# A change to a kernel

A Trainium2 kernel in raw Bass. Each change is traced through the code before it is run; then its result is given, and at the end why.

## The inputs

From the reference program:

~~~python
kernel_name = 'mk_adj_resnorm_d2_adj_r2_f394a6'
~~~

The reference program's inputs, by name, type and shape:

~~~text
x: float32 [8, 1024, 256]
adj: int32 [8, 1024, 1024]
L0_gnn_W: float32 [256, 256]
L0_gnn_b: float32 [256]
L0_gnn_attn: float32 [256, 256]
L1_gnn_attn_w: float32 [3, 512]
L1_gnn_attn_b: float32 [3]
L1_gnn_W1: float32 [3, 256, 1024]
L1_gnn_b1: float32 [3, 1024]
L1_gnn_W2: float32 [3, 1024, 256]
L1_gnn_b2: float32 [3, 256]
L1_gnn_g1: float32 [3, 256]
L1_gnn_beta1: float32 [3, 256]
L1_gnn_g2: float32 [3, 256]
L1_gnn_beta2: float32 [3, 256]
~~~

## The kernel

This version passes the check below. Parts that the changes do not touch are left out, as marked.

~~~python
from contextlib import ExitStack
import concourse.bass as bass
from concourse import mybir
P = 128
F32 = mybir.dt.float32
F32R = mybir.dt.float32r
BF16 = mybir.dt.bfloat16
I32 = mybir.dt.int32
ALU = mybir.AluOpType
ACT = mybir.ActivationFunctionType
KILO = 1024
MASKED = -1.0e30
# ... lines 13 to 15 left out
BANK = 512
# ... lines 17 to 20 left out
VS = 3
EARLY = 6
def shapes(x, w1):
    B, N, D = x.shape
    F = w1.shape[2]
    return B, N, D, F, N // P, D // P, F // P
def split_product(pe, out, hi_lo_left, hi_lo_right, start, stop):
    (left_hi, left_lo), (right_hi, right_lo) = hi_lo_left, hi_lo_right
    pe.matmul(out, left_hi, right_hi, start=start, stop=False)
    pe.matmul(out, left_lo, right_hi, start=False, stop=False)
    return pe.matmul(out, left_hi, right_lo, start=False, stop=stop)
def wait_alone(eng, passed, *waits):
    for sem, value in waits:
# ... lines 34 to 40 left out
class Memory:
    ALIGN = 32
    def __init__(self, nc, ctx, x, w1):
        B, N, D, _, NT, KD, _ = shapes(x, w1)
# ... lines 45 to 52 left out
        ctx.enter_context(nc.sbuf_tensor("arena", [P, (total + self.ALIGN) // 4], F32))
# ... lines 54 to 59 left out
        self.A = ctx.enter_context(nc.psum_tensor("A", [P, BANK // P, BANK], F32))
        self.PT = ctx.enter_context(nc.psum_tensor("PT", [P, N], F32))
        self.Y = ctx.enter_context(nc.psum_tensor("Y", [P, BANK // P, D], F32))
        self.G = [self.PT[:, i * BANK:(i + 1) * BANK] for i in range(2)]
# ... lines 64 to 80 left out
def first_stage(nc, ctx, mem, x, adj, W, bias, attn, aw0, x1_dram, mask_dram, w1, s_next_x):
    B, N, D, _, NT, KD, _ = shapes(x, w1)
# ... lines 83 to 85 left out
    TC = BANK // P
# ... lines 87 to 94 left out
    def sem(name):
        return ctx.enter_context(nc.semaphore("a_" + name))
# ... lines 97 to 110 left out
    half = sb("half", [P, 1])
    eps = sb("eps", [P, 1])
# ... lines 113 to 135 left out
    xo = sb("xo", [P, 2, D], F32, "rows at work")
    aw = sb("aw", [P, 2, D], F32, "rows at work")
    prod = sb("prod", [P, 2, D], F32, "rows at work")
    S = [mem.A[:, 2 * i:2 * i + 2, :].rearrange("p a n -> p (a n)") for i in range(2)]
    PT = mem.PT
# ... lines 141 to 143 left out
    s_half = sem("half")
# ... lines 145 to 191 left out
    def sync(sp, beside):
        def load_adj(b, k):
            sp.dma_start(adj_t[:, k % AR, :], adj[b, k * P:(k + 1) * P, :]).then_inc(s_adj[k % AR], 16)
        def load_xs(b, c):
            ts = slice(TC * c, TC * (c + 1))
# ... lines 197 to 355 left out
    def vector(dve, beside):
# ... lines 357 to 362 left out
        for n, (to, raw) in enumerate(((wn, w_in), (at, at_in))):
# ... lines 364 to 373 left out
        def folded_column(step, to, done):
            pair = mem.A[:, 2, 2 * KD * step:2 * KD * (step + 1)].rearrange("p (k i) -> p k i", i=2)
# ... lines 376 to 451 left out
        def norm(b, k, start):
# ... lines 453 to 528 left out
    def tensor(pe, beside, line_copied):
# ... lines 530 to 536 left out
        def fold(step, left, column, pairs):
            for k in range(KD):
                ks = slice(k * P, (k + 1) * P)
                for i in range(KD):
                    mm = split_product(pe, mem.A[:, step, k * D:(k + 1) * D], (left[0][:, i, ks], left[1][:, i, ks]),
                                       (wn[0][:, i, :], wn[1][:, i, :]), i == 0, i == KD - 1)
            mm.then_inc(s_fold, 1)
            pe.wait_ge(s_bias, 4 * step + 2)
            for k in range(KD):
                ks, at_k = slice(k * P, (k + 1) * P), 2 * (KD * step + k)
                for i in range(KD):
                    for part in range(2):
                        mm = pe.matmul(mem.A[:, 2, at_k:at_k + 2], column[part][:, i, ks], pairs[:, i, :],
                                       start=(i == 0 and part == 0), stop=(i == KD - 1 and part == 1))
            mm.then_inc(s_fold, 1)
        def project(b, par, p, start):
# ... lines 553 to 562 left out
            if part == 0:
                for q in range(TC):
                    mm = pe.transpose(out[:, q * P:(q + 1) * P], xs[:, TC * c + q, k * P:(k + 1) * P], ident[:, :])
            elif part == 1:
# ... lines 567 to 570 left out
                for i in range(KD):
                    mm = split_product(pe, out[:, :], (mid[0][:, i, os], mid[1][:, i, os]),
                                       (xT[par][0][:, i, cs], xT[par][1][:, i, cs]), i == 0, i == KD - 1)
            else:
# ... lines 575 to 577 left out
                for q in range(2):
                    ts = slice((2 * g + q) * P, (2 * g + q + 1) * P)
                    for i in range(KD):
                        mm = split_product(pe, out[:, q * D:(q + 1) * D], (xT[par][0][:, i, ts], xT[par][1][:, i, ts]),
                                           (wT[0][:, i, :], wT[1][:, i, :]), i == 0, i == KD - 1)
            mm.then_inc(s_mm, 1)
        def scores(b, par, j, start):
# ... lines 585 to 589 left out
            ts = slice(j * P, (j + 1) * P)
            for c in range(NC):
                cs = slice(c * BANK, (c + 1) * BANK)
                for k in range(KD):
                    mm = split_product(pe, S[j % 2][:, cs], (yT[par][0][:, k, ts], yT[par][1][:, k, ts]),
                                       (xT[par][0][:, k, cs], xT[par][1][:, k, cs]), k == 0, k == KD - 1)
            mm.then_inc(s_s, 1)
        def transpose_probs(b, j, start):
# ... lines 598 to 600 left out
            for g in range(2):
                if not start:
                    pe.wait_ge(s_tlo, 2 * n - 1 + g)
                for q in range(TC):
                    js = slice((TC * g + q) * P, (TC * g + q + 1) * P)
                    mm = pe.transpose(PT[:, js], t[j % 2][:, js], ident[:, :])
                mm.then_inc(s_tr, 1)
        def values(b, par, k, start):
# ... lines 609 to 618 left out
            for j in range(NT):
# ... lines 620 to 622 left out
                mm = pe.matmul(out[:, 0:D], hi[:, js], hn[par][1][:, j, :], start=False, stop=(j == NT - 1))
            mm.then_inc(s_pv, 1)
# ... lines 625 to 650 left out
    stage.tiles, stage.products, stage.quarter = B * NT, PJ, NC * KD
# ... lines 652 to 658 left out
def layer_buffers(nc, ctx, mem, x, w1, s_rows):
    B, N, D, F, NT, KD, KF = shapes(x, w1)
    L = Layers()
    def sb(name, shape, dt=F32, on="always"):
        return mem.place(name, shape, dt, on)
    def sem(name):
        return ctx.enter_context(nc.semaphore(name))
    LAYERS = w1.shape[0]
    DE = D + 2
    TC = BANK // P
    L.ident = mem.ident
    L.uv = mem.uv
    L.x = mem.x_rows
    L.A, L.G, L.Y, L.lines = mem.A, mem.G, mem.Y, mem.PT
    L.half = sb("half", [P, TC])
    L.minus = sb("minus", [P, TC])
    L.eps = sb("eps", [P, TC])
    L.ab = sb("ab", [P, LAYERS])
    L.ub = sb("ub", [P, 2, NT])
    L.vcol = sb("vcol", [P, NT])
    L.v8 = sb("v8", [P, VS, NT])
    L.v2 = sb("v2", [P, VS, NT])
    L.top = sb("top", [P, 2, NT])
    L.z = sb("z", [P, NT])
    L.small = sb("small", [P, 2, NT])
    L.m = sb("m", [P, NT])
    L.rcol = sb("rcol", [P, 2, NT])
    L.line = sb("line", [2 * NT, P])
    L.spare = sb("spare", [P, N], BF16)
    L.mask = [sb("mask0", [P, N], BF16)]
    mem.again("spare")
    L.early = sb("early", [P, TC, D])
    L.vrow = [sb("vrow0", [P, N], F32, "raw weights")]
    L.vrow.append(sb("vrow1", [P, N], F32, "xs"))
    L.mask += [sb(f"mask{i}", [P, N], BF16, "xs") for i in (1, 2)]
    L.t = sb("t", [P, NT, BANK], F32, "xT")
    L.rrow = sb("rrow", [P, 2, 2, BANK], F32, "weights")
    later = "adjacency and odd values"
    L.x_hi = [sb("x_hi0", [P, NT, DE], F32R, "even batch"), sb("x_hi1", [P, NT, DE], F32R, later)]
    L.x_lo = [sb("x_lo0", [P, NT, D], F32R, "even batch"), sb("x_lo1", [P, NT, D], F32R, later)]
    L.maskT = sb("maskT", [P, NT, BANK], BF16, "even batch")
    L.w = [sb(f"w{f}", [P, 4, D], F32R, "even batch" if f < EARLY else later) for f in range(KF)]
    L.x1 = sb("x1", [P, TC, D], F32, later)
    L.aw = sb("aw", [P, 2, D], F32, later)
    L.b1 = sb("b1", [P, LAYERS, KF], F32, later)
    L.g1 = sb("g1", [P, LAYERS, KD], F32, later)
    L.be1 = sb("be1", [P, LAYERS, KD], F32, later)
    L.b2 = sb("b2", [P, LAYERS, KD], F32, later)
    L.shift = sb("shift", [P, LAYERS, KD], F32, later)
    L.rinv = sb("rinv", [P, TC], F32, later)
    L.st = sb("st", [P, TC, 6], F32, later)
    L.mv = sb("mv", [P, TC, 2], F32, later)
    L.ve = sb("ve", [P, TC], F32, later)
    L.rstd = sb("rstd", [P, TC], F32, later)
    L.nm = sb("nm", [P, TC], F32, later)
    L.nmr = sb("nmr", [P, TC], F32, later)
    L.st2 = sb("st2", [P, TC, 6], F32, later)
    L.mv2 = sb("mv2", [P, TC, 2], F32, later)
    L.ve2 = sb("ve2", [P, TC], F32, later)
    L.rstd2 = sb("rstd2", [P, TC], F32, later)
    L.nm2 = sb("nm2", [P, TC], F32, later)
    L.nmr2 = sb("nmr2", [P, TC], F32, later)
    L.pT = [sb("pT_hi", [P, P_RING, BANK], F32R, "odd keys"), sb("pT_lo", [P, P_RING, BANK], F32R, "odd keys")]
    L.u = sb("u", [P, TC, D], F32, "odd keys")
    L.h = sb("h", [P, KD, BANK], F32, "rows at work")
    L.h_hi = sb("h_hi", [P, KD, BANK], F32R, "rows at work")
    L.h_lo = sb("h_lo", [P, KD, BANK], F32R, "rows at work")
    L.g = sb("g", [P, 2, BANK], F32, "probabilities transposed")
    L.g_hi = sb("g_hi", [P, G_RING, BANK], F32R, "probabilities transposed")
    L.g_lo = sb("g_lo", [P, G_RING, BANK], F32R, "probabilities transposed")
    L.xo = [sb("xo0", [P, TC, D], F32, "probabilities"), sb("xo1", [P, TC, D], F32, "odd keys")]
    L.prod = sb("prod", [P, 2, D], F32, "probabilities")
    L.g2 = sb("g2", [P, D], F32, "probabilities")
    L.be2 = sb("be2", [P, D], F32, "probabilities")
    L.s_consts = sem("consts")
    L.s_ones = sem("ones")
    L.s_columns = sem("columns")
    L.s_ab_in = sem("ab_in")
    L.s_shift = sem("shift")
    L.s_g2_in = sem("g2_in")
    L.s_aw_in = sem("aw_in")
    L.s_raw_in = sem("raw_in")
    L.s_raw_hi = sem("raw_hi")
    L.s_raw_lo = sem("raw_lo")
    L.s_split_out = sem("split_out")
    L.s_split_in = sem("split_in")
    L.s_x_hi = sem("x_hi")
    L.s_x_lo = sem("x_lo")
    L.s_vprep = sem("vprep")
    L.s_vlineT = sem("vlineT")
    L.s_vline = sem("vline")
    L.s_vline_out = sem("vline_out")
    L.s_vrow_in = [sem(f"vrow_in{i}") for i in range(2)]
    L.s_top = sem("top")
    L.s_cols = sem("cols")
    L.s_rlineT = sem("rlineT")
    L.s_rline = sem("rline")
    L.s_rline_out = sem("rline_out")
    L.s_rrow_in = [sem(f"rrow_in{i}") for i in range(2)]
    L.s_t = sem("t")
    L.s_tm = [sem(f"tm{i}") for i in range(4)]
    L.s_exp = sem("exp")
    L.s_lo = sem("lo")
    L.s_agg = sem("agg")
    L.s_rinv = sem("rinv")
    L.s_u = sem("u")
    L.s_st = sem("st")
    L.s_mv = sem("mv")
    L.s_rs = sem("rs")
    L.s_n1 = sem("n1")
    L.s_hT = sem("hT")
    L.s_h = sem("h")
    L.s_h_lo = sem("h_lo")
    L.s_ffn1 = sem("ffn1")
    L.s_gelu = sem("gelu")
    L.s_g_lo = sem("g_lo")
    L.s_ffn2 = sem("ffn2")
    L.s_st2 = sem("st2")
    L.s_mv2 = sem("mv2")
    L.s_rs2 = sem("rs2")
    L.s_n2 = sem("n2")
    L.s_scaled = sem("scaled")
    L.s_uv = sem("uv")
    L.s_xst = sem("xst")
    L.s_x1_in = sem("x1_in")
    L.s_fin = sem("fin")
# ... lines 785 to 790 stand in the diff
    L.s_maskT_out = [sem(f"maskT_out{i}") for i in range(2)]
    return L
class Engines:
# ... lines 794 to 798 left out
def graph_layers(nc, L, stage, x, rows, out, mask, turned, split, vline, rline, par):
    attn_w, attn_b, W1, b1, W2, b2, g1, be1, g2, be2 = par
    B, N, D, F, NT, KD, KF = shapes(x, W1)
    LAYERS = W1.shape[0]
    DE, TC = D + 2, BANK // P
    NCH = N // BANK
    C = B * NCH
    K = LAYERS * C
    NB = LAYERS * B
    HALF = NT // 2
    COLS = 7 * NCH
    SLOTS = stage.tiles
# ... lines 811 to 813 left out
    SPLIT_AT = {2 + 2 * f: f for f in range(KF)}
# ... lines 815 to 821 left out
    assert NCH == 2 and NT == NCH * TC and KF == NT and KD == 2
    mask_rows = mask.rearrange("t p n -> (t p) n")
    def layer_of(k):
        return k // C
    def new_layer(k):
        return k % C == 0
    def w1_part(part, f, i):
        return L.w[f][:, 1 - part, i * P:(i + 1) * P]
    def w2_part(part, f):
        return L.w[f][:, 3 - part, :]
    def split_at(k):
        f = k % C - 4
        return [f] if layer_of(k) < LAYERS - 1 and 0 <= f < KF else []
# ... lines 835 to 841 left out
    def sync(sp):
        def load_x(n):
# ... lines 844 to 847 left out
            if n >= B:
                sp.wait_ge(L.s_xst, 16 * (NCH * n + NCH - C))
# ... lines 850 to 854 left out
        def load_mask(r):
            if r >= NT * NB:
                return
            if r == 0:
                sp.wait_ge(L.s_split_out, 16 * KF)
# ... lines 860 to 866 left out
        def load_maskT(k, half):
# ... lines 868 to 871 left out
            else:
                for g in range(2 * half, 2 * half + 2):
                    sp.wait_ge(L.s_tm[g], 16 * k)
                sp.wait_ge(L.s_maskT_out[half], 16 * min(k, C))
            if k >= C:
                sp.dma_start(L.maskT[:, HALF * half:HALF * (half + 1), :], turned[k % C, half]).then_inc(L.s_maskT[half], 16)
                return
            r = BANK * (k % C)
            sp.dma_start_transpose(L.maskT[:, HALF * half:HALF * (half + 1), :],
                                   mask_rows[r:r + BANK, BANK * half:BANK * (half + 1)]).then_inc(L.s_maskT[half], 16)
        def store_maskT(k, half):
            sp.wait_ge(L.s_maskT[half], 16 * (k + 1))
            sp.dma_start(turned[k, half], L.maskT[:, HALF * half:HALF * (half + 1), :]).then_inc(L.s_maskT_out[half], 16)
# ... lines 885 to 900 left out
        def load_r(k):
            n, cs = k // 2, slice(k % 2 * BANK, (k % 2 + 1) * BANK)
# ... lines 903 to 913 left out
        def load_raw(layer, f):
            n = KF * layer + f
            if n > 0:
                sp.wait_ge(L.s_split_out, 16 * n)
            raw_weights(layer, f, L.x1 if layer > 0 else L.early, L.s_raw_in)
        def store_split(layer, f):
            sp.wait_ge(L.s_raw_lo, KF * layer + f + 1)
            sp.dma_start(split[layer, f], (L.x1 if layer > 0 else L.early)[:, :, :]).then_inc(L.s_split_out, 16)
        def load_split(layer, f):
            if f == 0:
                sp.wait_ge(L.s_split_out, 16 * KF * (layer + 1))
            if layer > 0:
                sp.wait_ge(L.s_ffn2, KF * (C * layer - 1) + f + 1)
# ... lines 927 to 931 left out
        def load_norm2(layer):
            if layer == 0:
                sp.wait_ge(stage.s_tr, 2 * SLOTS)
            else:
                sp.wait_ge(L.s_scaled, 2 * C * layer)
            sp.dma_start(L.g2[:, :], g2[layer].partition_broadcast(P)).then_inc(L.s_g2_in, 16)
            sp.dma_start(L.be2[:, :], be2[layer].partition_broadcast(P)).then_inc(L.s_g2_in, 16)
        def load_attention(layer):
            if layer > 1:
                sp.wait_ge(L.s_uv, 2 * TC * C * (layer - 1))
            for i in range(2):
                sp.dma_start(L.aw[:, i, :], attn_w[layer, i * D:(i + 1) * D].partition_broadcast(P)).then_inc(L.s_aw_in, 16)
        def load_x1(m):
            if m == K - C:
                sp.wait_ge(L.s_split_out, 16 * KF * LAYERS)
            else:
                sp.wait_ge(L.s_fin, m - (K - C))
            sp.dma_start(L.x1[:, :, :], rows[m - (K - C)]).then_inc(L.s_x1_in, 16)
        def store(m):
            xo = L.xo[m % 2]
            if layer_of(m) == LAYERS - 1:
                sp.wait_ge(L.s_out, TC * (m - (K - C) + 1))
                sp.dma_start(out[m - (K - C)], xo[:, :, :]).then_inc(L.s_xst, 16)
# ... lines 955 to 960 stand in the diff
                for dst, src in ((L.b1, b1), (L.g1, g1), (L.be1, be1), (L.b2, b2)):
                    for layer in range(LAYERS):
                        sp.dma_start(dst[:, layer, :], src[layer].rearrange("(k p) -> p k", p=P)).then_inc(L.s_columns, 16)
        def beside(slot):
# ... lines 965 to 988 left out
            if slot == LAST:
                for half in range(2):
                    load_maskT(0, half)
            if LAST < slot <= LAST + EARLY:
                load_split(0, slot - LAST - 1)
            if slot == LAST + 2:
                for half in range(2):
                    store_maskT(0, half)
# ... lines 997 to 1002 left out
        def rest():
# ... lines 1004 to 1007 left out
            for f in range(EARLY, KF):
# ... lines 1009 to 1013 left out
        def follow():
            for k in range(K + 2):
                tops = tops_of(k)
                if k % 2 == 0 and k < K - 2:
                    load_x(k // 2 + 1)
                if k == 0:
                    load_r(2)
# ... lines 1021 to 1027 stand in the diff
                for f in split_at(k):
                    load_raw(layer_of(k) + 1, f)
                for r in tops[:2]:
                    load_mask(r + MASKS)
                arriving = layer_of(k) if k < K and new_layer(k) else 0
# ... lines 1033 to 1035 left out
                if k >= 2 and layer_of(k - 2) < LAYERS - 1:
                    store(k - 2)
                if k + 2 < K:
# ... lines 1039 to 1043 left out
                for f in split_at(k):
                    store_split(layer_of(k) + 1, f)
                if arriving:
                    for f in range(3, KF - 3):
# ... lines 1048 to 1052 left out
                if arriving:
                    load_split(arriving, KF - 3)
                    load_split(arriving, KF - 2)
                for r in tops[2:]:
                    load_mask(r + MASKS)
                if arriving:
# ... lines 1059 to 1071 stand in the diff
            pool.memset(L.x_hi[i][:, :, D:D + 1].bitcast(F32), 1.0).then_inc(L.s_ones, 1)
            pool.memset(L.x_hi[i][:, :, D + 1:DE].bitcast(F32), 0.0).then_inc(L.s_ones, 1)
        def v_prepare(n):
            slot = NCH * n % C
            both = L.uv[:, slot:slot + NCH, :, :]
            if n >= B:
                pool.wait_ge(L.s_uv, 2 * TC * (NCH * n + NCH - C))
# ... lines 1079 to 1087 left out
            pool.tensor_scalar(L.ub[:, n % 2, :].rearrange("p (c t) -> p c t", c=NCH), both[:, :, 0, :],
                               L.ab[:, n // B:n // B + 1], None, ALU.add).then_inc(L.s_vprep, 1)
# ... lines 1090 to 1092 left out
            for dst, by in ((L.v8, 1.0 - SLOPE), (L.v2, SLOPE)):
                pool.tensor_scalar(dst[:, n % VS, :].rearrange("p (c t) -> p c t", c=NCH), both[:, :, 1, :], by, None,
                                   ALU.mult).then_inc(L.s_vprep, 1)
        def row_columns(n, part):
            done = COLS * n + COLS // NCH * part
            cs = slice(TC * part, TC * (part + 1))
# ... lines 1099 to 1101 left out
            pool.tensor_tensor(L.z[:, cs], L.ub[:, n % 2, cs], L.top[:, n % 2, cs], ALU.add).then_inc(L.s_cols, 1)
            pool.tensor_scalar(L.small[:, 1, cs], L.ub[:, n % 2, cs], SLOPE, None, ALU.mult).then_inc(L.s_cols, 1)
            pool.wait_ge(L.s_cols, done + 2)
            pool.tensor_scalar(L.small[:, 0, cs], L.z[:, cs], 0.0, 1.0 - SLOPE, ALU.is_ge, ALU.mult).then_inc(L.s_cols, 1)
            pool.wait_ge(L.s_cols, done + 3)
            pool.tensor_scalar(L.small[:, 0, cs], L.small[:, 0, cs], SLOPE, None, ALU.add).then_inc(L.s_cols, 1)
            pool.wait_ge(L.s_cols, done + 4)
            pool.tensor_tensor(L.m[:, cs], L.small[:, 0, cs], L.z[:, cs], ALU.mult).then_inc(L.s_cols, 1)
            pool.wait_ge(L.s_cols, done + 5)
            if n >= 1:
                pool.wait_ge(L.s_rlineT, n)
            pool.tensor_tensor(L.rcol[:, 0, cs], L.ub[:, n % 2, cs], L.m[:, cs], ALU.subtract).then_inc(L.s_cols, 1)
            pool.tensor_tensor(L.rcol[:, 1, cs], L.small[:, 1, cs], L.m[:, cs], ALU.subtract).then_inc(L.s_cols, 1)
        def deviation1(k):
# ... lines 1116 to 1118 left out
            pool.tensor_tensor(L.ve[:, :], L.mv[:, :, 1], L.eps[:, :], ALU.add).then_inc(L.s_rs, 1)
            pool.wait_ge(L.s_rs, 4 * k + 1)
            pool.tensor_tensor(L.rstd[:, :], L.ve[:, :], L.half[:, :], ALU.pow).then_inc(L.s_rs, 1)
            pool.tensor_tensor(L.nm[:, :], L.mv[:, :, 0], L.minus[:, :], ALU.mult).then_inc(L.s_rs, 1)
            pool.wait_ge(L.s_rs, 4 * k + 3)
            pool.tensor_tensor(L.nmr[:, :], L.nm[:, :], L.rstd[:, :], ALU.mult).then_inc(L.s_rs, 1)
        def deviation2(m):
# ... lines 1126 to 1128 left out
            pool.tensor_tensor(L.ve2[:, :], L.mv2[:, :, 1], L.eps[:, :], ALU.add).then_inc(L.s_rs2, 1)
            pool.wait_ge(L.s_rs2, 4 * m + 1)
            pool.tensor_tensor(L.rstd2[:, :], L.ve2[:, :], L.half[:, :], ALU.pow).then_inc(L.s_rs2, 1)
            pool.tensor_tensor(L.nm2[:, :], L.mv2[:, :, 0], L.minus[:, :], ALU.mult).then_inc(L.s_rs2, 1)
            pool.wait_ge(L.s_rs2, 4 * m + 3)
            pool.tensor_tensor(L.nmr2[:, :], L.nm2[:, :], L.rstd2[:, :], ALU.mult).then_inc(L.s_rs2, 1)
        def deviation3(i):
            pool.wait_ge(L.s_fin_mv, TC * (i + 1))
# ... lines 1137 to 1142 stand in the diff
                pool.wait_ge(L.s_maskT[g // 2], 16 * (k + 1))
                pool.dma_start(L.t[:, 2 * g:2 * g + 2, :], L.maskT[:, 2 * g:2 * g + 2, :], accum_op=ALU.add).then_inc(L.s_tm[g], 16)
        def beside(slot):
            if slot == 0:
                pool.memset(L.half[:, :], -0.5).then_inc(L.s_consts, 1)
                pool.memset(L.eps[:, :], EPS).then_inc(L.s_consts, 1)
                pool.memset(L.minus[:, :], -1.0).then_inc(L.s_consts, 1)
# ... lines 1150 to 1173 left out
        def rest():
            add_masks(1, range(2, 4))
            deviation1(0)
            pool.wait_ge(stage.s_pv, SLOTS)
            pool.wait_ge(stage.s_t, SLOTS)
            for i in range(2):
# ... lines 1180 to 1186 stand in the diff
                        row_columns((k + 2) // 2, part)
                for n in v_made(k):
                    v_prepare(n)
                if k + 1 < K:
                    add_masks(k + 1, range(1))
                if k < K:
# ... lines 1193 to 1202 stand in the diff
            act.wait_ge(L.s_vlineT, n + 1)
            if n == 1:
                act.wait_ge(L.s_vline_out, 16)
# ... lines 1206 to 1221 left out
        def exps(k, j):
            n = NT * k + j
            bias = L.v2[:, k // 2 % VS, j:j + 1]
# ... lines 1225 to 1229 left out
            act.activation(L.pT[0][:, n % P_RING, :], L.t[:, j, :], ACT.Exp, bias=bias).then_inc(L.s_exp, 1)
            act.activation(L.t[:, j, :], L.t[:, j, :], ACT.Exp, bias=bias).then_inc(L.s_exp, 1)
        def h(m, i):
            layer = layer_of(m)
            act.wait_ge(L.s_hT, KD * m + i + 1)
            if m == 0 and i == 0:
                act.wait_ge(L.s_shift, 1)
                act.wait_ge(stage.s_uv, 2 * SLOTS)
# ... lines 1238 to 1245 stand in the diff
            if t == 0:
                act.wait_ge(L.s_rs, 4 * (k + 1))
            act.activation(L.u[:, t, :], L.u[:, t, :], ACT.Identity, bias=L.nmr[:, t:t + 1],
                           scale=L.rstd[:, t:t + 1]).then_inc(L.s_n1, 1)
        def n2(m):
            xo = L.xo[m % 2]
            act.wait_ge(L.s_rs2, 4 * (m + 1))
            if m >= 2:
                act.wait_ge(L.s_xst, 16 * (m - 1))
# ... lines 1255 to 1260 stand in the diff
            act.wait_ge(L.s_ffn1, n + 1)
            if n == 0:
                act.wait_ge(stage.s_pv, SLOTS)
            if n >= 2:
                act.wait_ge(L.s_g_lo, n - 1)
            act.activation(L.g[:, n % 2, :], L.G[f % 2][:, :], ACT.Gelu, bias=bias).then_inc(L.s_gelu, 1)
            if n >= G_RING:
                act.wait_ge(L.s_ffn2, n - G_RING + 1)
            act.activation(L.g_hi[:, n % G_RING, :], L.G[f % 2][:, :], ACT.Gelu, bias=bias).then_inc(L.s_gelu, 1)
        def raw_hi(layer, f):
            n = KF * layer + f
            to = L.x1 if layer > 0 else L.early
# ... lines 1273 to 1291 left out
        def rest():
# ... lines 1293 to 1296 left out
            for k in range(1, K + 2):
                ffn = k <= K
                for j in range(LEAD, NT):
                    if k < K:
                        exps(k, j)
                    if k == 1 and j == NT - 3:
                        for t in range(TC):
                            n1(0, t)
# ... lines 1305 to 1312 stand in the diff
                    if f == 1 and k == 1:
                        x_hi(2)
                    if f == 2 and k + 2 < K:
# ... lines 1316 to 1321 left out
                    if f in (5, 6) and k < K:
                        for t in (0, 1) if f == 5 else (2, 3):
                            n1(k, t)
                    if f == 1 and k < K:
                        for i in split_at(k):
                            raw_hi(layer_of(k) + 1, i)
                if k + 1 < K:
# ... lines 1329 to 1331 left out
    def vector(dve):
        def row_top(r):
# ... lines 1334 to 1340 left out
            dve.tensor_tensor_reduce(out=L.spare[:, :], in0=L.vrow[VROW_AT[n]][:, :], in1=L.mask[MASK_AT[r]][:, :], scale=1.0, scalar=LOWEST,
                                     op0=ALU.add, op1=ALU.max, accum_out=L.top[:, n % 2, s:s + 1]).then_inc(L.s_top, 1)
        def score(k, j):
# ... lines 1344 to 1349 left out
            dve.scalar_tensor_tensor(L.t[:, j, :], L.rrow[:, 0, k % 2, :], L.v8[:, k // 2 % VS, j:j + 1], L.rrow[:, 1, k % 2, :],
                                     ALU.add, ALU.max).then_inc(L.s_t, 1)
        def p_lo(k, j):
# ... lines 1353 to 1355 left out
            dve.tensor_tensor(L.pT[1][:, i, :], L.t[:, j, :], L.pT[0][:, i, :].bitcast(F32), ALU.subtract).then_inc(L.s_lo, 1)
        def sums(k):
# ... lines 1358 to 1365 left out
            for t in range(TC):
                dve.scalar_tensor_tensor(L.u[:, t, :], L.A[:, t, 0:D], L.rinv[:, t:t + 1], L.x[:, k // 2 % 2, TC * (k % 2) + t, :],
                                         ALU.mult, ALU.add).then_inc(L.s_u, 1)
        def stats1(k):
            n = TC * k
            for t in range(TC):
                dve.wait_ge(L.s_u, n + t + 1)
                dve.bn_stats(L.st[:, t, :], L.u[:, t, :]).then_inc(L.s_st, 1)
            if k >= 1:
                dve.wait_ge(L.s_rs, 4 * k)
            for t in range(TC):
                dve.wait_ge(L.s_st, n + t + 1)
                dve.bn_aggr(L.mv[:, t, :], L.st[:, t, :]).then_inc(L.s_mv, 1)
        def stats2(m):
            n = TC * m
            for t in range(TC):
                if t == 0:
                    dve.wait_ge(L.s_ffn2, KF * (m + 1))
                dve.bn_stats(L.st2[:, t, :], L.Y[:, t, :]).then_inc(L.s_st2, 1)
            for t in range(TC):
                dve.wait_ge(L.s_st2, n + TC * max(0, m - (K - C)) + t + 1)
                dve.bn_aggr(L.mv2[:, t, :], L.st2[:, t, :]).then_inc(L.s_mv2, 1)
        def scaled(m, step):
            xo = L.xo[m % 2]
            if step == 0:
                dve.wait_ge(L.s_n2, TC * (m + 1))
                if new_layer(m):
                    dve.wait_ge(L.s_g2_in, 32 * (layer_of(m) + 1))
                dve.tensor_tensor(xo[:, :, :], xo[:, :, :], L.g2[:, :].unsqueeze(1).to_broadcast([P, TC, D]),
                                  ALU.mult).then_inc(L.s_scaled, 1)
                return
            dve.wait_ge(L.s_scaled, 2 * m + 1)
            dve.tensor_tensor(xo[:, :, :], xo[:, :, :], L.be2[:, :].unsqueeze(1).to_broadcast([P, TC, D]),
                              ALU.add).then_inc(L.s_scaled, 1)
        def projections(m, tiles):
            slot = m % C
            xo = L.xo[m % 2]
            if 0 in tiles:
                dve.wait_ge(L.s_scaled, 2 * (m + 1))
                if new_layer(m):
                    dve.wait_ge(L.s_aw_in, 32 * (layer_of(m) + 1))
            for t in tiles:
                for i in range(2):
# ... lines 1409 to 1411 left out
                    dve.scalar_tensor_tensor(L.prod[:, i, :], xo[:, t, :], 1.0, L.aw[:, i, :], ALU.mult, ALU.mult,
                                             accum_out=L.uv[:, slot, i, t:t + 1]).then_inc(L.s_uv, 1)
        def x_lo(j, half):
            par, s = j // 2 % 2, TC * (j % 2) + 2 * half
            if half == 0:
                dve.wait_ge(L.s_x_hi, j + 1)
            dve.tensor_tensor(L.x_lo[par][:, s:s + 2, :], L.x[:, par, s:s + 2, :], L.x_hi[par][:, s:s + 2, 0:D].bitcast(F32),
                              ALU.subtract).then_inc(L.s_x_lo, 1)
        def h_lo(m):
            for i in range(KD):
                dve.wait_ge(L.s_h, 2 * (KD * m + i + 1))
                dve.scalar_tensor_tensor(L.h_lo[:, i, :], L.h[:, i, :], L.b2[:, layer_of(m), i:i + 1], L.h_hi[:, i, :].bitcast(F32),
                                         ALU.subtract, ALU.subtract).then_inc(L.s_h_lo, 1)
        def g_lo(m, f):
            n = KF * m + f
            dve.wait_ge(L.s_gelu, 2 * (n + 1))
            dve.tensor_tensor(L.g_lo[:, n % G_RING, :], L.g[:, n % 2, :], L.g_hi[:, n % G_RING, :].bitcast(F32),
                              ALU.subtract).then_inc(L.s_g_lo, 1)
        def final_sum(m):
            i = m - (K - C)
            xo = L.xo[m % 2]
            dve.wait_ge(L.s_x1_in, 16 * (i + 1))
            dve.wait_ge(L.s_scaled, 2 * (m + 1))
            dve.tensor_tensor(xo[:, :, :], xo[:, :, :], L.x1[:, :, :], ALU.add).then_inc(L.s_fin, 1)
        def final_stats(m):
            i = m - (K - C)
            xo = L.xo[m % 2]
            n = TC * i
            dve.wait_ge(L.s_fin, i + 1)
            for t in range(TC):
                dve.bn_stats(L.st2[:, t, :], xo[:, t, :]).then_inc(L.s_st2, 1)
            for t in range(TC):
                dve.wait_ge(L.s_st2, TC * (m + 1) + n + t + 1)
                dve.bn_aggr(L.mv2[:, t, :], L.st2[:, t, :]).then_inc(L.s_fin_mv, 1)
        def final_norm(m):
            i = m - (K - C)
            xo = L.xo[m % 2]
            dve.wait_ge(L.s_fin_rs, 2 * (i + 1))
# ... lines 1450 to 1455 stand in the diff
            dve.tensor_tensor(to[:, 0:4:2, :].bitcast(F32R), to[:, 0:4:2, :], to[:, 1:4:2, :],
                              ALU.subtract).then_inc(L.s_raw_lo, 1)
        def shifts():
            dve.wait_ge(L.s_columns, 16 * 4 * LAYERS)
            dve.tensor_tensor(L.shift[:, :, :], L.be1[:, :, :], L.b2[:, :, :], ALU.add).then_inc(L.s_shift, 1)
        def beside(slot):
# ... lines 1462 to 1468 left out
            if slot in (LAST + 5, LAST + 6):
                for half in range(2):
                    x_lo(slot - LAST - 5, half)
# ... lines 1472 to 1495 left out
        def rest():
            p_lo(1, 0)
            sums(0)
# ... lines 1499 to 1506 stand in the diff
                if agg:
                    for j in range(LEAD, LEAD + 2):
                        p_lo(k, j)
                if old:
# ... lines 1511 to 1523 left out
                if ffn:
                    h_lo(k - 1)
# ... lines 1526 to 1530 left out
                for f in range(KF):
# ... lines 1532 to 1540 left out
                    if f in (2, 3) and old:
                        scaled(k - 2, f - 2)
                    if f in (4, 5) and k + 2 < K:
# ... lines 1544 to 1546 left out
                    if old and not projected:
                        if f == 4:
                            final_sum(k - 2)
                        if f == 5:
                            final_stats(k - 2)
# ... lines 1552 to 1557 stand in the diff
                if after:
                    p_lo(k + 1, 0)
                if old and not projected:
                    final_norm(k - 2)
                if after:
                    p_lo(k + 1, 1)
                for r in tops[3:4]:
# ... lines 1565 to 1570 stand in the diff
            pe.wait_ge(L.s_vprep, 4 * n + 1)
            pe.transpose(dst, L.vcol[:, :], L.ident[:, :]).then_inc(L.s_vlineT, 1)
        def r_line(n, dst):
            pe.wait_ge(L.s_cols, COLS * (n + 1))
            pe.transpose(dst, L.rcol[:, :, :].rearrange("p a s -> p (a s)"), L.ident[:, :]).then_inc(L.s_rlineT, 1)
# ... lines 1576 to 1580 left out
        def transpose_n1(m):
            pe.wait_ge(L.s_n1, TC * (m + 1))
            if m == 0:
                pe.wait_ge(stage.s_tlo, 2 * SLOTS)
            else:
                pe.wait_ge(L.s_gelu, 2 * KF * m)
            for i in range(KD):
                for t in range(TC):
                    mm = pe.transpose(L.G[i][:, t * P:(t + 1) * P], L.u[:, t, i * P:(i + 1) * P], L.ident[:, :])
                mm.then_inc(L.s_hT, 1)
        def aggregate(k):
# ... lines 1592 to 1600 left out
            for j in range(NT):
                n = NT * k + j
                pe.wait_ge(L.s_lo, n + 1)
                for t in range(TC):
                    ts = slice(t * P, (t + 1) * P)
                    hi, lo = L.pT[0][:, n % P_RING, ts], L.pT[1][:, n % P_RING, ts]
                    pe.matmul(L.A[:, t, 0:DE], hi, L.x_hi[par][:, j, :], start=(j == 0), stop=False)
                    pe.matmul(L.A[:, t, 0:DE], lo, L.x_hi[par][:, j, :], start=False, stop=False)
                    mm = pe.matmul(L.A[:, t, 0:D], hi, L.x_lo[par][:, j, :], start=False, stop=(j == NT - 1))
                mm.then_inc(L.s_agg, 1)
        def residual(m):
# ... lines 1612 to 1615 left out
            for t in range(TC):
                for i in range(KD):
                    pe.matmul(L.Y[:, t, i * P:(i + 1) * P], L.h[:, i, t * P:(t + 1) * P], L.ident[:, :],
                              start=(t % 2 == 0 and i == 0), stop=False, is_transpose=True)
        def up(m, f):
# ... lines 1621 to 1633 stand in the diff
            pe.wait_ge(L.s_g_lo, n + 1)
            last = f == KF - 1
            for t in range(TC):
                ts = slice(t * P, (t + 1) * P)
                hi, lo = L.g_hi[:, n % G_RING, ts], L.g_lo[:, n % G_RING, ts]
# ... lines 1639 to 1645 stand in the diff
            if slot in V_AT:
                v_line(V_AT[slot], L.lines[0:NT, 0:P])
            if slot in R_AT:
                r_line(R_AT[slot], L.lines[0:2 * NT, 0:P])
        def rest():
# ... lines 1651 to 1657 stand in the diff
                up(k - 1, 1)
                residual(k - 1)
                for f in range(KF):
                    if f + 2 < KF:
                        up(k - 1, f + 2)
                    if f == 1 and k < K:
                        pe.wait_ge(L.s_u, TC * (k + 1))
                        for n in v_made(k):
                            v_line(n, L.A[0:NT, 2, 0:P])
# ... lines 1667 to 1672 stand in the diff
    engines.sync, engines.gpsimd, engines.scalar, engines.vector, engines.tensor = sync, gpsimd, scalar, vector, tensor
    return engines
def program(nc, x, adj, L0_W, L0_b, L0_attn, attn_w, attn_b, W1, b1, W2, b2, g1, beta1, g2, beta2, out):
    B, N, D, _, NT, _, _ = shapes(x, W1)
    TC = BANK // P
    C = B * N // BANK
    layers = W1.shape[0]
    rows = nc.dram_tensor("rows", (layers * C * TC, P, D), F32, kind="Internal").ap()
    mask = nc.dram_tensor("mask", (B * NT, P, N), BF16, kind="Internal").ap()
    turned = nc.dram_tensor("turned", (C, 2, P, NT // 2, BANK), BF16, kind="Internal").ap()
# ... lines 1683 to 1687 left out
    par = (attn_w, attn_b, W1, b1, W2, b2, g1, beta1, g2, beta2)
# ... lines 1689 to 1693 left out
        L = layer_buffers(nc, ctx, mem, x, W1, s_rows)
# ... lines 1695 to 1739 left out
~~~

## The check

Each version is built for the chip and then run in the instruction-level simulator with its race detector on. The run must end, and the outputs must be finite and agree with the reference within bounds. A version can fail by a data race, a semaphore race, a deadlock, NaN or inf, wrong values, a read of memory that it has not written, or a refusal by the build. The simulator fills memory that was never written with NaN and refuses most reads of bytes that still belong to an earlier tile. The race detector takes semaphore waits and drains, with what follows from them, as order. Queue order serves between TensorE's matmuls and transposes, except in the row-tile case below; on another engine it does not order a compute instruction's write after an earlier compute instruction's read, whatever the distance. It also counts as data races, when nothing orders them, two engines on one PSUM bank and 32-partition quadrant, reads included; two matmuls from different row tiles of one tiling mode into one bank and quadrant; and two Pool instructions in which different Q7 cores both read or both write the same 16 partitions, the cores being counted from each operand's start partition. A wait on an engine's compute instruction covers its earlier compute instructions. Most reads of SBUF or PSUM bytes last written under another tensor's name are refused, padding included.

## Change 1, to the kernel above

~~~diff
--- before.py
+++ after.py
@@ -785,6 +785,11 @@
     L.s_fin_mv = sem("fin_mv")
     L.s_fin_rs = sem("fin_rs")
     L.s_out = sem("out")
+    L.s_last_bank = sem("last_bank")
+    L.s_end = sem("end_step")
+    L.s_end_rs = sem("end_rs")
+    L.s_end_out = [sem(f"end_out{i}") for i in range(2)]
+    L.s_end_line = sem("end_line")
     L.s_x_in = s_rows
     L.s_mask = [sem(f"mask_in{i}") for i in range(MASKS)]
     L.s_maskT = [sem(f"maskT_in{i}") for i in range(2)]
@@ -955,6 +960,11 @@
             else:
                 sp.wait_ge(L.s_scaled, 2 * (m + 1))
                 sp.dma_start(rows[m + C], xo[:, :, :]).then_inc(L.s_xst, 16)
+        def store_last():
+            for pair in range(2):
+                ts = slice(2 * pair, 2 * pair + 2)
+                sp.wait_ge(L.s_end_out[pair], 2)
+                sp.dma_start(out[C - 1][:, ts, :], L.xo[(K - 1) % 2][:, ts, :]).then_inc(L.s_xst, 16)
         def columns():
             sp.wait_ge(stage.s_pv, SLOTS)
             with nc.allow_non_contiguous_dma("columns of the layers' vectors"):
@@ -1021,7 +1031,7 @@
                 if k + 1 < C:
                     for half in range(2):
                         store_maskT(k + 1, half)
-                if 2 <= k and layer_of(k - 2) == LAYERS - 1:
+                if 2 <= k <= K and layer_of(k - 2) == LAYERS - 1:
                     load_x1(k - 2)
                 if k % 2 == 1 and k + 2 < K:
                     load_r(k + 2)
@@ -1059,13 +1069,17 @@
                     load_split(arriving, KF - 1)
                 if k + 2 < K:
                     load_maskT(k + 2, 1)
-                if k >= 2 and layer_of(k - 2) == LAYERS - 1:
+                if k == K:
+                    load_x1(K - 1)
+                if 2 <= k <= K and layer_of(k - 2) == LAYERS - 1:
                     store(k - 2)
+                if k == K + 1:
+                    store_last()
                 if 2 <= k <= K and new_layer(k - 1):
                     load_norm2(layer_of(k - 1))
                     if layer_of(k - 1) + 1 < LAYERS:
                         load_attention(layer_of(k - 1) + 1)
-            sp.wait_ge(L.s_xst, 16 * K)
+            sp.wait_ge(L.s_xst, 16 * (K + 1))
         return beside, rest
     def gpsimd(pool):
         def ones(i):
@@ -1137,6 +1151,18 @@
             pool.tensor_tensor(L.ve2[:, :], L.mv2[:, :, 1], L.eps[:, :], ALU.add).then_inc(L.s_fin_rs, 1)
             pool.wait_ge(L.s_fin_rs, 2 * i + 1)
             pool.tensor_tensor(L.rstd2[:, :], L.ve2[:, :], L.half[:, :], ALU.pow).then_inc(L.s_fin_rs, 1)
+        def end_deviation(pair, norm):
+            ts = slice(2 * pair, 2 * pair + 2)
+            step = 4 * pair + 2 * norm
+            pool.wait_ge(L.s_end, 1 + 12 * pair + (4 if norm == 0 else 12))
+            pool.tensor_tensor(L.ve2[:, ts], L.mv2[:, ts, 1], L.eps[:, ts], ALU.add).then_inc(L.s_end_rs, 1)
+            pool.wait_ge(L.s_end_rs, step + 1)
+            pool.tensor_tensor(L.rstd2[:, ts], L.ve2[:, ts], L.half[:, ts], ALU.pow).then_inc(L.s_end_rs, 1)
+            if norm == 1 and pair == 0:
+                pool.tensor_tensor(L.nm2[:, ts], L.mv2[:, ts, 0], L.minus[:, ts], ALU.mult).then_inc(L.s_end_line, 1)
+                pool.wait_ge(L.s_end_rs, step + 2)
+                pool.wait_ge(L.s_end_line, 1)
+                pool.tensor_tensor(L.nmr2[:, ts], L.nm2[:, ts], L.rstd2[:, ts], ALU.mult).then_inc(L.s_end_line, 1)
         def add_masks(k, groups):
             for g in groups:
                 pool.wait_ge(L.s_t, NT * k + 2 * g + 2)
@@ -1180,7 +1206,7 @@
                 pool.wait_ge(stage.s_mst[i], 16 * SLOTS // 2)
             ones(1)
             for k in range(1, K + 2):
-                if k >= 2:
+                if 2 <= k <= K:
                     deviation2(k - 2)
                 if k % 2 == 0 and (k + 2) // 2 < NB:
                     for part in range(NCH):
@@ -1193,10 +1219,12 @@
                     deviation1(k)
                 if k + 1 < K:
                     add_masks(k + 1, range(1, 3))
-                if k - 2 >= K - C:
+                if K - C <= k - 2 <= K - 2:
                     deviation3(k - 2 - (K - C))
                 if k + 1 < K:
                     add_masks(k + 1, range(3, 4))
+            for pair, norm in ((0, 0), (0, 1), (1, 0), (1, 1)):
+                end_deviation(pair, norm)
         return beside, rest
     def scalar(act):
         def copy_v_line(n, src):
@@ -1238,8 +1266,8 @@
                 for j in range(2):
                     act.wait_ge(stage.s_st[j], 16 * SLOTS // 2)
             if m >= 1:
-                act.wait_ge(L.s_ffn2, KF * m)
-            for dst, shift in ((L.h, L.shift), (L.h_hi, L.be1)):
+                act.wait_ge(L.s_ffn1, KF * m)
+            for dst, shift in ((L.h_hi, L.be1), (L.h, L.shift)):
                 act.activation(dst[:, i, :], L.G[i][:, :], ACT.Identity, bias=shift[:, layer, i:i + 1],
                                scale=L.g1[:, layer, i:i + 1]).then_inc(L.s_h, 1)
         def n1(k, t):
@@ -1255,6 +1283,12 @@
             for t in range(TC):
                 act.activation(xo[:, t, :], L.Y[:, t, :], ACT.Identity, bias=L.nmr2[:, t:t + 1],
                                scale=L.rstd2[:, t:t + 1]).then_inc(L.s_n2, 1)
+        def end_norm():
+            xo = L.xo[(K - 1) % 2]
+            act.wait_ge(L.s_end_line, 2)
+            for t in range(2):
+                act.activation(xo[:, t, :], xo[:, t, :], ACT.Identity, bias=L.nmr2[:, t:t + 1],
+                               scale=L.rstd2[:, t:t + 1]).then_inc(L.s_end_out[0], 1)
         def gelu(m, f):
             n = KF * m + f
             bias = L.b1[:, layer_of(m), f:f + 1]
@@ -1305,8 +1339,10 @@
                 if ffn:
                     for i in range(KD):
                         h(k - 1, i)
-                if k >= 2:
+                if 2 <= k <= K:
                     n2(k - 2)
+                if k == K + 1:
+                    end_norm()
                 for f in range(KF):
                     if ffn:
                         gelu(k - 1, f)
@@ -1450,6 +1486,44 @@
             for t in range(TC):
                 dve.tensor_scalar(xo[:, t, :], xo[:, t, :], L.mv2[:, t, 0:1], L.rstd2[:, t:t + 1], ALU.subtract,
                                   ALU.mult).then_inc(L.s_out, 1)
+        def end_sum():
+            dve.wait_ge(L.s_x1_in, 16 * C)
+            dve.tensor_tensor(L.x1[:, :, :], L.x1[:, :, :], L.be2[:, :].unsqueeze(1).to_broadcast([P, TC, D]),
+                              ALU.add).then_inc(L.s_end, 1)
+        def end(pair):
+            xo = L.xo[(K - 1) % 2]
+            tiles = (2 * pair, 2 * pair + 1)
+            done = 1 + 12 * pair
+            dve.wait_ge(L.s_last_bank, pair + 1)
+            for t in tiles:
+                dve.bn_stats(L.st2[:, t, :], L.Y[:, t, :]).then_inc(L.s_end, 1)
+            for i, t in enumerate(tiles):
+                dve.wait_ge(L.s_end, done + 1 + i)
+                dve.bn_aggr(L.mv2[:, t, :], L.st2[:, t, :]).then_inc(L.s_end, 1)
+            dve.wait_ge(L.s_end, done + 4)
+            for t in tiles:
+                if t == 0:
+                    dve.wait_ge(L.s_xst, 16 * (K - 2))
+                dve.scalar_tensor_tensor(xo[:, t, :], L.Y[:, t, :], L.mv2[:, t, 0:1], L.g2[:, :], ALU.subtract,
+                                         ALU.mult).then_inc(L.s_end, 1)
+            for i, t in enumerate(tiles):
+                dve.wait_ge(L.s_end, done + 5 + i)
+                if i == 0:
+                    dve.wait_ge(L.s_end_rs, 4 * pair + 2)
+                dve.scalar_tensor_tensor(xo[:, t, :], xo[:, t, :], L.rstd2[:, t:t + 1], L.x1[:, t, :], ALU.mult,
+                                         ALU.add).then_inc(L.s_end, 1)
+            for i, t in enumerate(tiles):
+                dve.wait_ge(L.s_end, done + 7 + i)
+                dve.bn_stats(L.st2[:, t, :], xo[:, t, :]).then_inc(L.s_end, 1)
+            for i, t in enumerate(tiles):
+                dve.wait_ge(L.s_end, done + 9 + i)
+                dve.bn_aggr(L.mv2[:, t, :], L.st2[:, t, :]).then_inc(L.s_end, 1)
+            if pair == 0:
+                return
+            dve.wait_ge(L.s_end_rs, 8)
+            for t in tiles:
+                dve.tensor_scalar(xo[:, t, :], xo[:, t, :], L.mv2[:, t, 0:1], L.rstd2[:, t:t + 1], ALU.subtract,
+                                  ALU.mult).then_inc(L.s_end_out[1], 1)
         def raw_lo(layer, f):
             to = L.x1 if layer > 0 else L.early
             dve.wait_ge(L.s_raw_hi, KF * layer + f + 1)
@@ -1499,8 +1573,8 @@
             p_lo(1, 1)
             stats1(0)
             p_lo(1, 2)
-            for k in range(1, K + 2):
-                old = 2 <= k
+            for k in range(1, K + 1):
+                old = 2 <= k <= K
                 agg, ffn, after = k < K, k <= K, k + 1 < K
                 projected = old and layer_of(k - 2) < LAYERS - 1
                 tops = tops_of(k)
@@ -1552,6 +1626,8 @@
                     if f == 6 or k == 1 and f in (4, 5):
                         for r in tops[f - 4:f - 3]:
                             row_top(r)
+                    if f == 7 and k == K:
+                        end_sum()
                     if f == 3 and agg:
                         for i in split_at(k):
                             raw_lo(layer_of(k) + 1, i)
@@ -1565,6 +1641,8 @@
                     row_top(r)
                 if after:
                     p_lo(k + 1, 2)
+            for pair in range(2):
+                end(pair)
         return beside, rest
     def tensor(pe):
         def v_line(n, dst):
@@ -1621,13 +1699,18 @@
             n = KF * m + f
             if f >= 2:
                 pe.wait_ge(L.s_gelu, 2 * (n - 1))
-            else:
-                pe.wait_ge(L.s_h_lo, KD * (m + 1))
+            if f == 1:
+                pe.wait_ge(L.s_h, 2 * KD * (m + 1))
             if new_layer(m) and f == 0:
                 pe.wait_ge(L.s_split_in, 16 * KF * (layer_of(m) + 1))
             for i in range(KD):
-                mm = split_product(pe, L.G[f % 2][:, :], (w1_part(0, f, i), w1_part(1, f, i)),
-                                   (L.h_hi[:, i, :], L.h_lo[:, i, :]), i == 0, i == KD - 1)
+                if f == 0:
+                    pe.wait_ge(L.s_h, 2 * (KD * m + i + 1))
+                pe.matmul(L.G[f % 2][:, :], w1_part(0, f, i), L.h_hi[:, i, :], start=(i == 0), stop=False)
+                pe.matmul(L.G[f % 2][:, :], w1_part(1, f, i), L.h_hi[:, i, :], start=False, stop=False)
+                if f == 0:
+                    pe.wait_ge(L.s_h_lo, KD * m + i + 1)
+                mm = pe.matmul(L.G[f % 2][:, :], w1_part(0, f, i), L.h_lo[:, i, :], start=False, stop=(i == KD - 1))
             mm.then_inc(L.s_ffn1, 1)
         def down(m, f):
             n = KF * m + f
@@ -1639,7 +1722,10 @@
                 pe.matmul(L.Y[:, t, :], hi, w2_part(0, f), start=False, stop=False)
                 pe.matmul(L.Y[:, t, :], hi, w2_part(1, f), start=False, stop=False)
                 mm = pe.matmul(L.Y[:, t, :], lo, w2_part(0, f), start=False, stop=last and t % 2 == 1)
-            mm.then_inc(L.s_ffn2, 1)
+                if m == K - 1 and last and t % 2 == 1:
+                    mm.then_inc(L.s_last_bank, 1)
+            if not (m == K - 1 and last):
+                mm.then_inc(L.s_ffn2, 1)
         def beside(slot):
             if slot in V_AT or slot in R_AT:
                 pe.wait_ge(stage.s_tlo, 2 * (slot + 2))
@@ -1651,7 +1737,8 @@
             aggregate(0)
             aggregate(1)
             for k in range(1, K + 1):
-                transpose_n1(k - 1)
+                if k < K:
+                    transpose_n1(k - 1)
                 if 1 < k < K:
                     aggregate(k)
                 up(k - 1, 0)
@@ -1667,6 +1754,8 @@
                     if f == 2:
                         for n in r_made(k):
                             r_line(n, L.A[0:2 * NT, 0, 0:P])
+                    if k == K - 1 and f == KF - 1:
+                        transpose_n1(K - 1)
                     down(k - 1, f)
         return beside, line_copied, rest
     engines = Engines()
~~~

### Trace

1. The diff, hunk by hunk.
- Buffers: six new semaphores: last_bank, end_step, end_rs, end_out0, end_out1, end_line.
- sync: `store_last` (two half stores of `out[C - 1]`); `load_x1` and `store` limited to k <= K; `load_x1(K - 1)` moved to k == K; final wait 16*(K+1).
- gpsimd: `end_deviation` on ve2, rstd2, nm2, nmr2; deviation2 and deviation3 stop at m = K-2.
- scalar: `h` waits on s_ffn1 and writes h_hi before h; `end_norm` replaces n2(K-1).
- vector: `end_sum` at k == K, f == 7; the loop ends at K; `end(0)`, `end(1)`.
- tensor: `up` waits in finer steps; `down(K-1, 7)` signals s_last_bank per Y bank; transpose_n1(K-1) moves ahead of down(K-2, 7).

2. `h`: does s_ffn1 >= KF*m release L.h, h_hi and h_lo? Their readers are residual(m-1), up(m-1, 0..7) and DVE's h_lo(m-1). PE issues up 0, up 1, residual, then up 2..7. The Trainium skill's TensorE page says matmuls complete in program order, so the increment of up(m-1, 7) covers residual(m-1). up(m-1, 0) waited `L.s_h_lo` to KD*(m-1)+2, so DVE's reads are covered too. DVE writes h_lo(m) only after s_h for m. The g_hi ring keeps its own `L.s_ffn2, n - G_RING + 1`, and DVE's g_lo follows s_gelu. Closed.

3. `up(m, 0)` writes G[0] while ACT may still read G[1]. For m = 0: i = 0 waits s_h >= 2, which is both reads of G[0] by h(0, 0). Then s_h_lo >= 1 precedes the h_lo[:, 0] read. i = 1 waits s_h >= 4 and s_h_lo >= 2. up(0, 1) waits s_h >= 4 before writing G[1]. PT is [P, 1024] fp32, so G[0] and G[1] are separate banks. For m = K-1 the same values are offset by 4(K-1) and 2(K-1). The start flag is on i == 0's first product and stop on i == 1's last, as `split_product` had them. Swapping h and h_hi keeps two increments per i, and h_lo waits for both. residual(m) reads L.h after up(m, 1)'s s_h wait. Nothing breaks.

4. Moved transpose_n1(K-1): can it deadlock, or overwrite G? It waits s_n1 >= 4K and s_gelu >= 16(K-1). ACT emits n1(K-1, 0..3) at k = K-1, f = 5 and 6, then gelu(K-2, 7). All up(K-2, f) are issued by f = 5. gelu(K-2, 7) needs s_ffn2 >= 8(K-1) - G_RING, met by down(K-2, 6) or earlier. Neither needs down(K-2, 7). The 16(K-1) value means both gelu reads of each G tile are over. n1(K-1) needs aggregate(K-1), issued earlier in that PE iteration. ACT's h(K-1) then needs s_ffn1 >= 8(K-1), already coming. No cycle; at k = K the call is skipped, so s_hT is still counted once per i.

5. `down(K-1, 7)`: t = 1 and t = 3 each increment s_last_bank; s_ffn2 stops at 8K-1. Who needs 8K? gelu needs at most 8K - G_RING; load_split at most 8(C(LAYERS-1)-1)+8; stats2(m) needs 8(m+1). The stats2 call line is left out. The visible `old = 2 <= k <= K` and the neighbouring n2(k-2) and deviation2(k-2) agree with m = k-2, so m <= K-2 and the largest value is 8(K-1). No printed line waits for 8K.
Y is [P, 4, 256] fp32: tiles 0 and 1 fill one bank, 2 and 3 the next. `end(0)` reads the first bank after value 1 while PE writes only the second; `end(1)` waits 2. No bank conflict.

6. s_end counts. end_sum gives 1. Pair 0: stats 3, aggr 5, first product 7, second 9, stats 11, aggr 13. Pair 1 starts at done = 13 and ends at 25. DVE's waits done+1+i, +4, +5+i, +7+i, +9+i each name the producer just before. Pool's waits are 5, 13, 17, 25, equal to the aggregates' ends. s_end_rs goes 2, 4, 6, 8; DVE waits 2, then 6, then 8. Pool's order (0,0), (0,1), (1,0), (1,1) asks for 5, 13, 17, 25 in rising order. DVE reaches 13 with s_end_rs 2 and 17 without any further Pool result. No deadlock.

7. Overwrites among small tiles. Pool's first end write of ve2/rstd2 against deviation3(K-2) and final_norm(K-2): final_norm waited s_fin_rs, and s_end >= 5 covers DVE's earlier reads. nm2 and nmr2 against n2(K-2): scaled(K-2) waited s_n2, so DVE's s_end carries it. end's bn_stats on st2 follows final_norm's s_fin_rs wait, itself after s_fin_mv, so the old bn_aggr reads are finished. The first bn_aggr onto mv2 waits s_end >= 2, a DVE instruction later than final_norm's reads. The second bn_aggr onto mv2 follows s_end_rs >= 2 (Pool's read) and s_end >= 7 (DVE's). rstd2 is rewritten only after s_end 13 or 25, past the product that read it. ve2 likewise.

8. x1. SP at k = K issues load_x1(K-2) (s_fin >= C-2), later load_x1(K-1) (s_fin >= C-1). The latter comes from final_sum(K-2) at DVE k = K, f == 4. end_sum at f == 7 waits 16C. SP does not wait on anything after f == 4 before that load, by the printed lines. The two loads cannot share increments: the second starts after a sum that had already waited 16(C-1). be2 and g2 are the last layer's: scaled waited s_g2_in, and load_norm2 is not called for layer_of(K).

9. xo and s_xst. Parity (K-1)%2 was last stored by store(K-3), so 16(K-2) is the count wanted. Could store(K-2), in flight beside it, fill that count? The Trainium skill's DMA page warns about two DMAs sharing one semaphore. The removed n2(K-1) waited the same value and could likewise run with store(K-2) issued: its s_rs2 came from DVE work after final_norm(K-2). The set of increments that can meet the value is unchanged, since store_last starts only after this wait. It stays a small doubt about DMA completion order. The final wait counts K-1 full stores plus two halves, K+1.

10. ACT against DVE on xo. end_norm waits s_end_line >= 2; Pool reached that after s_end 13 and s_end_rs 4, so tiles 0 and 1, their statistics and rstd2 are final. DVE then works on tiles 2 and 3. Each s_end_out gets exactly 2, from ACT and from DVE. ACT's two in-place activations touch disjoint tiles.

11. Arithmetic: (Y-mean)*g2, times rstd, plus (x1+be2), is the former norm, scale and sum. Then (x-mean)*rstd, or x*rstd + (-mean*rstd), with minus = -1 and half = -0.5. Operands: one PSUM input per DVE instruction, Pool only SBUF from partition 0, [P, 2] shapes on both sides. All new reads are of bytes written under their own names. The semaphore total cannot be formed from the printed lines; growth is six.

12. Nothing found fails. The riskiest access is up(m, 0) writing G[0] before all of h is done, closed by `pe.wait_ge(L.s_h, 2 * (KD * m + i + 1))`. Next is the s_xst count of step 9. The forecast is a pass.

Verdict before the run: it passes the check (chance of passing: 86 in 100).

### Result

The version passed the check. It also gave the right result on a Trainium2 chip.

## Why change 1 passed

A near version failed with a semaphore race:

~~~text
SemaphoreRace: DVE (I-19769) increments semaphore 206:out from 62 to 63 and is not ordered after SP (I-2171)'s wait for it >= 62, which can be met by Activation (I-10525) (incremented it to 61), Activation (I-10526) (incremented it to 62) and also by Activation (I-10525) (incremented it to 61) and this update: on hardware the wait may pass after either.
~~~

From that version to this one:

~~~diff
--- before.py
+++ after.py
@@ -789,4 +789,5 @@
     L.s_end = sem("end_step")
     L.s_end_rs = sem("end_rs")
+    L.s_end_out = [sem(f"end_out{i}") for i in range(2)]
     L.s_end_line = sem("end_line")
     L.s_x_in = s_rows
@@ -963,5 +964,5 @@
             for pair in range(2):
                 ts = slice(2 * pair, 2 * pair + 2)
-                sp.wait_ge(L.s_out, TC * (C - 1) + 2 * (pair + 1))
+                sp.wait_ge(L.s_end_out[pair], 2)
                 sp.dma_start(out[C - 1][:, ts, :], L.xo[(K - 1) % 2][:, ts, :]).then_inc(L.s_xst, 16)
         def columns():
@@ -1288,5 +1289,5 @@
             for t in range(2):
                 act.activation(xo[:, t, :], xo[:, t, :], ACT.Identity, bias=L.nmr2[:, t:t + 1],
-                               scale=L.rstd2[:, t:t + 1]).then_inc(L.s_out, 1)
+                               scale=L.rstd2[:, t:t + 1]).then_inc(L.s_end_out[0], 1)
         def gelu(m, f):
             n = KF * m + f
@@ -1523,5 +1524,5 @@
             for t in tiles:
                 dve.tensor_scalar(xo[:, t, :], xo[:, t, :], L.mv2[:, t, 0:1], L.rstd2[:, t:t + 1], ALU.subtract,
-                                  ALU.mult).then_inc(L.s_out, 1)
+                                  ALU.mult).then_inc(L.s_end_out[1], 1)
         def raw_lo(layer, f):
             to = L.x1 if layer > 0 else L.early
~~~

The final store is split into halves, and the two halves are finished by different engines: ScalarE's `end_norm` for tiles 0 and 1, VectorE's `end(1)` for tiles 2 and 3. Nothing orders VectorE's last two `tensor_scalar` increments after SP's wait for the first half, or after ScalarE's increments.

The near version counted both on `L.s_out`. SP waited `TC * (C - 1) + 2 * (pair + 1)`, which is 62 for pair 0 (TC = 4, so C = 16). The message shows ScalarE's I-10525 and I-10526 raising it to 61 and 62, and VectorE's I-19769 raising it to 63. One ScalarE increment and one VectorE increment could also give 62, so SP could store tile 1 before ScalarE had finished it. The message states the rule: a wait must not be one that different increments can meet.

Here `sp.wait_ge(L.s_end_out[pair], 2)` reads a semaphore with one producer. `L.s_end_out[0]` receives only ScalarE's two increments and `L.s_end_out[1]` only VectorE's two, so 2 means both tiles of that half are done. The other shared work is ordered: `end_norm` waits `L.s_end_line` 2, and `L.s_end` is raised by VectorE alone.

The trace in hindsight. The forecast was right. Step 10 decided it: "Each s_end_out gets exactly 2, from ACT and from DVE" is the fact that protects the store, though it is stated without naming the race it prevents, and step 12 ranks other accesses as riskiest. Step 5 rested on the left-out `stats2` call; the passing run settles that nothing needs `s_ffn2` at 8K. The run also settles that the six added semaphores fit. The doubt in step 9, store(K-3) and store(K-2) sharing `s_xst`, is not settled for every chip timing by one right result; the Trainium skill's DMA page warns of that form.

To carry over. When the last output is split so that two unordered engines each finish a part, check that the wait before each part's store cannot be met by increments of the other engine in place of its own; a running total on one shared semaphore, short of the sum of both parts, can be met by the other part.
